# A change to a kernel

A Trainium2 kernel in raw Bass. Each change is traced through the code before it is run; then its result is given, and at the end why.

## The inputs

From the reference program:

~~~python
kernel_name = 'mk_recurrent_d1_jaxref_r8_9545c3'
~~~

The reference program's inputs, by name, type and shape:

~~~text
L0_attn_qkv: float32 [2, 1024, 256]
L0_attn_in_proj: float32 [768, 256]
L0_attn_in_proj_bias: float32 [768]
L0_attn_out_w: float32 [256, 256]
L0_attn_out_b: float32 [256]
L0_attn_alibi_slopes: float32 [16]
L0_ffn_w_norm: float32 [256]
L0_ffn_w_router: float32 [256, 32]
L0_ffn_w_gate: float32 [32, 256, 176]
L0_ffn_w_up: float32 [32, 256, 176]
L0_ffn_w_down: float32 [32, 176, 256]
L0_ffn_sw_gate: float32 [256, 704]
L0_ffn_sw_up: float32 [256, 704]
L0_ffn_sw_down: float32 [704, 256]
L0_ffn_w_shared_gate: float32 [256, 1]
~~~

## The kernel

This version passes the check below. Parts that the changes do not touch are left out, as marked.

~~~python
from contextlib import ExitStack
import concourse.bass as bass
from concourse import mybir
F32 = mybir.dt.float32
F32R = mybir.dt.float32r
BF16 = mybir.dt.bfloat16
I32 = mybir.dt.int32
U32 = mybir.dt.uint32
ALU = mybir.AluOpType
ACT = mybir.ActivationFunctionType
AX_X = mybir.AxisListType.X
P = 128
B, S, D = 2, 1024, 256
T = B * S
NT = T // P
NQ = S // P
KC = D // P
H = 16
DH = D // H
E, TOPK, F, CAP = 32, 4, 176, 128
FE = F // 2
FS = 704
NF = -(-FS // P)
FSZ = [min(P, FS - P * c) for c in range(NF)]
SCALE = float(DH) ** -0.5
FLOOR = 1e-10
MASK = -1e30
LN_SLOPE = -0.6931471805599453 / (1 << 23)
LN_BASE = 0.6931471805599453 * (127 - 0.0430)
LN_EPS, RMS_EPS = 1e-5, 1e-6
UNITS = B * H
SLOTS = 4
SPLIT_ROWS = 6 * DH
SHIFT = SPLIT_ROWS
ROWS = SHIFT + 3 + 12
# ... lines 36 to 43 stand in the diff
    return QK1 + j if b else QK0 + j + (j >= 4)
def step_tile(s):
    return NQ - 1 - s
AHEAD = 2 * NQ
P1_BANK = [0, 2, 0, 2, 0, 1, 0, 2]
P2_BANK = [4, 4, 4, 4, 3, 3, 3, 3]
P2_LATE = [4, 0, 4, 0, 3, 0, 3, 0]
def prob_offset(s):
    return s * (s + 1) // 2 * P
VALUE_BATCH = (range(0, 6), range(6, 8))
def value_order(batch):
    queues = {c: [(s, c) for s in VALUE_BATCH[batch] if step_tile(s) <= NQ - 1 - c] for c in range(4)}
    filled = {c: 0 for c in queues}
    order = []
    while any(queues.values()):
        c = min((c for c in queues if queues[c]), key=lambda c: (filled[c], -c))
        s, _ = queues[c].pop(0)
        filled[c] += 2 if c >= step_tile(s) else 1
        order.append((s, c))
    return order
def build(nc, x, in_proj, in_b, out_w, out_b, slopes, w_norm, w_router, w_gate, w_up, w_down,
          sw_gate, sw_up, sw_down, w_sg, out):
    ctx = ExitStack()
    with ctx:
        def sb(name, shape, dt=F32):
            return ctx.enter_context(nc.sbuf_tensor(name, shape, dt))
        def sem(name):
            return ctx.enter_context(nc.semaphore(name))
# ... lines 72 to 78 left out
        q_alibi = dram("q_alibi", (UNITS, 15, S), BF16)
        k_alibi = dram("k_alibi", (UNITS, 15, S), BF16)
        att_rows = dram("att_rows", (B * D, S))
        XN = sb("XN", [P, NT, D])
        STACKS = sb("STACKS", [P, 2 * SLOTS, S], BF16)
# ... lines 84 to 89 left out
        VS = sb("VS", [P, UNITS, NQ * DH])
        PB = sb("PB", [P, 2, 36 * P])
        pbf = PB[:, :, :].rearrange("p a n -> p (a n)")
        OH = pbf[:, 0:2048].rearrange("p (t k e) -> p t k e", t=NT, k=TOPK)
        PROD = pbf[:, 2048:4096].rearrange("p (t k e) -> p t k e", t=NT, k=TOPK)
# ... lines 95 to 101 left out
        QS = [STACKS[:, r, :] for r in range(SLOTS)]
# ... lines 103 to 105 left out
        WD = [sb(f"WD{r}", [FE, 2, D]) for r in range(SLOTS)]
# ... lines 107 to 121 left out
        IDB = sb("IDB", [P, P], BF16)
# ... lines 123 to 142 left out
        LE = pbf[:, 8448:8960].rearrange("p (t e) -> p t e", e=E)
        W4 = sb("W4", [P, NT, TOPK])
        W4E = sb("W4E", [P, NT, TOPK])
        ZS = sb("ZS", [P, NT])
        ZR = sb("ZR", [P, NT])
        SGE = sb("SGE", [P, NT])
        SG = sb("SG", [P, NT])
        IO32 = sb("IO32", [P, E])
        IDXF = sb("IDXF", [P, NT, TOPK])
# ... lines 152 to 158 stand in the diff
        TS = sb("TS", [P, KC, NT])
        XS = sb("XS", [P, KC, B, NQ])
        XS2 = sb("XS2", [P, KC, B, NQ])
        UL = sb("UL", [P, UNITS, 2])
        NEGM = sb("NEGM", [P, 2, NQ])
        LSUM = sb("LSUM", [P, 2, NQ])
        LNS = sb("LNS", [P, NQ])
# ... lines 166 to 172 stand in the diff
        XET = sb("XET", [P, KC, P])
        IDX = sb("IDX", [P, SLOTS, 4], I32)
        RT = sb("RT", [P, BLK])
        HE = sb("HE", [FE, 2, CAP])
        HS = sb("HS", [P, NF, BLK])
        YE = sb("YE", [P, 2, D])
        ZROW = HS[0:H, 0:2, :].rearrange("p a n -> p (a n)").bitcast(BF16)
        hsf = HS[:, :, :].rearrange("p a n -> p (a n)")
        WN = hsf[:, 512:512 + D]
# ... lines 182 to 184 left out
        RWS = XE[:, 1, :].bitcast(I32).rearrange("p (t k w) -> p t k w", t=NT, k=TOPK)
# ... lines 186 to 188 left out
        PSB = ctx.enter_context(nc.psum_tensor("PSB", [P, 8, 512], F32))
        psf = PSB[:, :, :].rearrange("p a n -> p (a n)")
# ... lines 191 to 234 left out
        exp1_done = sem("exp1_done")
        p2_ready = sem("p2_ready")
        exp2_done = sem("exp2_done")
        clamp_done = sem("clamp_done")
        pv_done = sem("pv_done")
        v_ready = sem("v_ready")
        o_evacuated = sem("o_evacuated")
        o_stored = [sem(f"o_stored{r}") for r in range(SLOTS)]
        seed_ready = sem("seed_ready")
# ... lines 244 to 249 stand in the diff
        tanh_ready = sem("tanh_ready")
        silu_chain = sem("silu_chain")
        silu_done = sem("silu_done")
        block_ready = sem("block_ready")
        scale_ready = sem("scale_ready")
        idx_ready = sem("idx_ready")
        xe_loaded = [sem(f"xe_loaded{r}") for r in range(2)]
        xet_ready = sem("xet_ready")
        ye_ready = sem("ye_ready")
# ... lines 259 to 270 left out
        def bank(n):
            return PSB[:, n % 8, :]
# ... lines 273 to 280 left out
            b, t = 2 * g // NQ, 2 * g % NQ
            return VS[:, b * H:(b + 1) * H, DH * t:DH * (t + 2)].rearrange("p h (a d) -> p a h d", a=2)
        def products_of(n):
            return bank(n).rearrange("p (a h d) -> p a h d", a=2, d=DH)
        def hold(eng, semaphore, count):
            eng.wait_ge(semaphore, count)
            eng.sem_inc(held, 1)
        def unit(it, k, per=1, add=0):
            return it * (SLOTS * per) + (per * k + add)
# ... lines 290 to 306 stand in the diff
                return ye_ready, unit(it, k, 1, 1)
            if task != GU and k % SLOTS == 3:
                return shared_out, turn(it, k, SLOTS, 2, 1 if task == SA else 2)
            return silu_done, silu(it, k, task) + 1
        def phases(eng, phase):
            phase(0, 0, True, True)
            phase(0, 1, False, True)
            with eng.Fori(0, UNITS // SLOTS - 1) as it:
                for k in range(2, SLOTS + 2):
                    phase(it, k, False, True)
            phase(UNITS // SLOTS - 1, 2, False, False)
            phase(UNITS // SLOTS - 1, 3, False, False)
        def is_last(it, k):
            return isinstance(it, int) and unit(it, k) == UNITS - 1
        block = ctx.enter_context(nc.Block())
        @block.sync
        def _(sp):
# ... lines 324 to 345 left out
            sp.dma_start(SWD[0:FSZ[-1], NF - 1, :], sw_down[P * (NF - 1):FS, :]).then_inc(sw_loaded, 16)
# ... lines 347 to 351 left out
            for b in range(B):
                qa = q_alibi[b * H:(b + 1) * H, 3:15].rearrange("h (p r) s -> h p r s", r=4)
                ka = k_alibi[b * H:(b + 1) * H, 3:15].rearrange("h (p r) s -> h p r s", r=4)
                for dst, r, src in ((qa, 0, None), (qa, 2, None), (ka, 1, None), (ka, 3, None),
# ... lines 356 to 358 left out
                    sp.dma_start(dst[:, :, r, :], source).then_inc(alibi_stored, 16)
# ... lines 360 to 381 left out
            def load_operand(t, rows, plan, alibi, u_head, u, semaphore):
                one = rows[:, bass.ds(u_head, DH), :]
                for r, part in enumerate(plan):
                    sp.dma_start(t[r * DH:(r + 1) * DH, :], one[part]).then_inc(semaphore, 16)
                sp.dma_start(t[SHIFT:ROWS, :], alibi[bass.ds(u, 1)].rearrange("a r s -> (a r) s"))\
                    .then_inc(semaphore, 16)
            def load_queries(u_head, u, slot):
                load_operand(QS[slot], q_parts, (0, 1, 2, 0, 1, 0), q_alibi, u_head, u, stack_loaded[slot])
# ... lines 390 to 394 left out
            def load_expert(u, slot):
# ... lines 396 to 399 left out
                sp.dma_start(WD[slot][:, :, :], w_down[bass.ds(u, 1)].rearrange("o (a p) d -> p (o a) d", p=FE))\
# ... lines 401 to 415 left out
            sp.wait_ge(sw_split, 2 * SLOTS)
            for u in range(4):
                load_expert(u, u)
            for r in range(RING):
                sp.wait_ge(split_stored[r], 16 * len(range(r, 16, RING)))
            def phase(it, k):
                hold(sp, p2_ready, unit(it, k, NQ))
                bank_, before = aux(it, k - 1, DN)
                hold(sp, aux_ready[bank_], before + 1)
# ... lines 425 to 430 stand in the diff
                for c in range(4):
                    sp.dma_start(rows[:, c:NQ - c:NQ - 1 - 2 * c, :], OEV[32 * c:32 * c + DH, k % SLOTS, :, :])\
# ... lines 433 to 438 stand in the diff
            def load_attended(b):
# ... lines 440 to 446 stand in the diff
            sp.wait_ge(xe_loaded[(UNITS - 1) % 2], 16 * (UNITS // 2))
            load_attended(0)
            sp.wait_ge(v_ready, UNITS)
            sp.dma_start(X, x_t).then_inc(x_again, 16)
            store_heads(UNITS // SLOTS - 1, 2)
            store_heads(UNITS // SLOTS - 1, 3)
            for r in range(SLOTS):
                sp.wait_ge(o_stored[r], 64 * (UNITS // SLOTS + 1))
            load_attended(1)
            sp.wait_ge(moe_added, 16 * UNITS)
# ... lines 457 to 465 left out
        def _(pe):
# ... lines 467 to 479 left out
            def transpose_rows(base, src_t, ready):
                for g in range(8):
                    o = begin(base + g)
                    pe.wait_ge(ready, 2 * g + 2)
# ... lines 484 to 550 left out
            def pass1(it, k, s):
# ... lines 552 to 562 left out
                q = QS[slot][0:ROWS, i * P:(i + 1) * P]
                for c0 in range(0, w, 512):
                    c1 = min(c0 + 512, w)
                    pe.matmul(psf[:, base + c0:base + c1], q, KS[slot][0:ROWS, c0:c1],
                              start=True, stop=(c1 < w), skip_group_check=True)
                pe.matmul(psf[:, base + i * P:base + w], IDB[:, :], MQ[:, :],
                          start=False, stop=True, skip_group_check=True).then_inc(p1_ready, 1)
            def pass2(it, k, s, ahead):
                j = step_tile(s)
# ... lines 572 to 578 stand in the diff
                    pe.wait_ge(exp2_done, unit(it, k, NQ, s))
                else:
                    pe.wait_ge(exp1_done, UNITS * NQ)
                    pe.wait_ge(exp2_done, unit(it, k, NQ, s - 1))
                w = P * (NQ - j)
                key = KS[slot][0:ROWS, j * P:(j + 1) * P]
                for c0 in range(0, w, 512):
                    c1 = min(c0 + 512, w)
                    pe.matmul(psf[:, base + c0:base + c1], key, QS[slot][0:ROWS, j * P + c0:j * P + c1],
                              start=True, stop=(c0 > 0), skip_group_check=True)
                pe.matmul(psf[:, base:base + P], IDB[:, :], MK[:, :],
                          start=False, stop=True, skip_group_check=True).then_inc(p2_ready, 1)
            def values(it, k, batch):
                par = k % 2
                if batch == 0:
                    pe.wait_ge(o_evacuated, unit(it, k))
                    pe.wait_ge(v_ready, unit(it, k, 1, 1))
                pe.wait_ge(clamp_done, unit(it, k, NQ, VALUE_BATCH[batch][-1] + 1))
                for s, c in value_order(batch):
                    j, far = step_tile(s), NQ - 1 - c
                    probs = PB[:, par, prob_offset(s):prob_offset(s) + (s + 1) * P].rearrange("p (t q) -> p t q", q=P)
                    o = PSB[32 * c:32 * c + 32, O_BANK, 0:2 * P].rearrange("p (t q) -> p t q", q=P)
                    v = VH[:, par, j, :]
                    if c >= j:
                        ins = pe.matmul(o, v, probs[:, c - j:far - j + 1:far - c, :],
                                        start=False, stop=(j == 0), skip_group_check=True)
                    else:
# ... lines 606 to 639 stand in the diff
                for f in range(2):
                    for c in range(KC):
                        ins = pe.matmul(o[0:FE, (2 * part + f) * P:(2 * part + f + 1) * P],
                                        w[:, c, f * FE:(f + 1) * FE], XET[:, c, :],
                                        start=(c == 0), stop=(c == KC - 1))
                if part:
                    ins.then_inc(ready, 1)
            def expert_down(it, k, o, ready):
                slot = k % SLOTS
                pe.wait_ge(silu_done, silu(it, k, GU) + 1)
# ... lines 650 to 661 stand in the diff
                    if ch == 0 and part == 0:
                        pe.wait_ge(block_ready, turn(it, k, SLOTS, 2, 2))
                    high, left = (SWUH, SWUL) if part else (SWGH, SWGL)
                    for c in range(KC):
                        for w, v in ((high, XFH), (high, XFL), (left, XFH)):
                            ins = pe.matmul(o[0:m, part * BLK:(part + 1) * BLK], w[:, c, ch * P:ch * P + m],
                                            v[:, c, :], start=(c == 0 and v is XFH and w is high),
                                            stop=(c == KC - 1 and w is left))
                else:
                    if which == 0 and part == 0:
                        pe.wait_ge(silu_done, silu(it, k, GU))
                    for ch in range(3 * part, 3 * part + 3):
                        m = FSZ[ch]
                        ins = pe.matmul(o[:, 0:D], HS[0:m, ch, which * P:(which + 1) * P], SWD[0:m, ch, :],
                                        start=(ch == 0), stop=(ch == NF - 1))
                if part:
                    ins.then_inc(ready, 1)
# ... lines 679 to 685 stand in the diff
                last = is_last(it, k)
                for s in range(NQ):
# ... lines 688 to 715 stand in the diff
                pe.wait_ge(att_loaded[2 * g // NQ], 16)
                if g == AUX:
                    pe.wait_ge(ye_ready, UNITS)
                    pe.wait_ge(shared_out, 2 * (UNITS // SLOTS))
                for a in range(2):
                    t = 2 * g + a
                    b, tb = t // NQ, t % NQ
                    for c in range(KC):
                        ins = pe.matmul(PSB[:, g, a * D:(a + 1) * D], ATTS[:, c, b, tb * P:(tb + 1) * P],
                                        OWT[:, c, :], start=(c == 0), stop=False)
                    ins = pe.matmul(PSB[:, g, a * D:(a + 1) * D], ONEF[:, :], OBR[:, :], start=False, stop=True)
                ins.then_inc(fin_mm, 1)
        @block.scalar
        def _(act):
            def task(n):
                act.wait_ge(pro_ready[n % 8], n // 8 + 1)
                return bank(n)
            def evacuate(n, dst, src):
                act.activation(dst, src, ACT.Copy).then_inc(pro_free[n % 8], 1)
            act.wait_ge(stat_ready, 1)
            act.activation(NRM[:, 1, :], NRM[:, 0, :], ACT.Sqrt).then_inc(sqrt_ready, 1)
            for m in range(3):
                n = W0 + m
                evacuate(n, WIT[:, :, 2 * m * P:(2 * m + 2) * P].rearrange("p c (a m) -> p a c m", a=2),
                         task(n).rearrange("p (a c m) -> p a c m", a=2, c=KC))
            evacuate(W0 + 3, OWT[:, :, :].rearrange("p c (a m) -> p a c m", a=2),
                     task(W0 + 3).rearrange("p (a c m) -> p a c m", a=2, c=KC))
# ... lines 743 to 751 left out
            def evacuate_rows(base, dst):
                for g in range(8):
                    n = base + g
                    evacuate(n, dst[:, :, 2 * g * P:(2 * g + 2) * P].rearrange("p c (a m) -> p a c m", a=2),
                             task(n).rearrange("p (a c m) -> p a c m", a=2, c=KC))
            evacuate_rows(XF0, XFT)
            for g in range(2):
                n = R0 + g
                evacuate(n, LG[:, 8 * g:8 * g + 8, :],
                         task(n).rearrange("p (t e) -> p t e", e=64)[:, :, 0:E + 1])
# ... lines 762 to 770 left out
            def qk(b):
                for j in range(8):
                    n, i, m = qk_task(b, j), 8 * b + j, j % 4
                    scale = SCALE if m < 2 else 1.0
                    o = task(n)
# ... lines 776 to 791 left out
            for g in range(0, 8, 2):
                task(V0 + g)
                evacuate(V0 + g, values_of(g), products_of(V0 + g))
            o = task(U0)
# ... lines 796 to 798 left out
            def exp1(it, k, s):
# ... lines 800 to 803 left out
                if s == 0 and k >= 2:
                    act.wait_ge(c_parts_ready, unit(it, k, 1, -1))
# ... lines 806 to 809 left out
                if s == 0 and k >= 2:
                    act.wait_ge(pv_done, unit(it, k, 2, -2))
                act.wait_ge(p2_ready, unit(it, k, NQ, s + 1))
                act.activation(PB[:, k % 2, prob_offset(s):prob_offset(s) + (s + 1) * P],
                               psf[:, base:base + (s + 1) * P], ACT.Exp).then_inc(exp2_done, 1)
            def exp_seed(it, k):
                act.wait_ge(seed_ready, unit(it, k, 1, 1))
                act.activation(LEX[:, :], LNS[:, :], ACT.Exp).then_inc(seed_exp, 1)
            def aux_task(it, k, a):
# ... lines 819 to 838 stand in the diff
                    act.activation(dst, o[:, 0:D], ACT.Copy, scale=SGB[:, which:which + 1]).then_inc(shared_out, 1)
            for u in range(2):
                for s in range(NQ):
# ... lines 842 to 849 stand in the diff
                act.activation(YE[:, k % 2, :], o[:, 0:D], ACT.Copy,
# ... lines 851 to 879 stand in the diff
                act.activation(e, XN[:, 2 * g:2 * g + 2, :].rearrange("p a d -> p (a d)"), ACT.Tanh, scale=0.5).then_inc(fin_e, 1)
        @block.vector
        def _(dve):
            link = Link(dve, dve_self)
            def root(stats, n):
                dve.wait_ge(sqrt_ready, n)
                link(dve.reciprocal(stats[:, 2, :], stats[:, 1, :]))
                link(dve.tensor_tensor(stats[:, 3, :], stats[:, 2, :], stats[:, 2, :], ALU.mult))
                link(dve.tensor_tensor(stats[:, 4, :], stats[:, 3, :], stats[:, 0, :], ALU.mult))
# ... lines 889 to 907 left out
            link(dve.tensor_tensor(SLR[:, 0:1], SL[:, :], SLB[:, 0:1], ALU.subtract))
            link(dve.tensor_copy(SLB[:, 1:2], SLR[:, 0:1]))
            link(dve.tensor_tensor(SLR[:, 1:2], SLR[:, 0:1], SLB[:, 1:2], ALU.subtract))
# ... lines 911 to 918 left out
            for t in range(NT):
                dve.tensor_scalar(XN[:, t, :], XN[:, t, :], MV[:, t, 0:1], NRM[:, 5, t:t + 1],
                                  ALU.subtract, ALU.mult).then_inc(xn_ready, 1)
# ... lines 922 to 942 left out
            link(dve.tensor_copy(IDXF[:, :, :], I8[:, :, 0:TOPK]))
# ... lines 944 to 946 left out
            link(dve.tensor_tensor(OH, IO32[:, :].unsqueeze(1).unsqueeze(1).broadcast_to([P, NT, TOPK, E]),
                                   IDXF[:, :, :].unsqueeze(3).broadcast_to([P, NT, TOPK, E]), ALU.is_equal))
# ... lines 949 to 956 left out
            dve.tensor_tensor(LS0[:, :, :], LG[:, :, 0:E], V8[:, :, 0:1].broadcast_to([P, NT, E]), ALU.subtract)\
                .then_inc(router_shifted, 1)
            dve.tensor_tensor(W4[:, :, :], V8[:, :, 0:TOPK], V8[:, :, 0:1].broadcast_to([P, NT, TOPK]),
                              ALU.subtract).then_inc(router_shifted, 1)
# ... lines 961 to 963 left out
            def third_part(i):
                dve.wait_ge(second_ready, i + 1)
                dve.tensor_tensor(SPL[i % RING][:, 2, :], QV[i % RING], SPL[i % RING][:, 1, :], ALU.subtract)\
                    .then_inc(split_ready, 1)
            def qk_split(b):
                for j in range(8):
# ... lines 970 to 972 left out
                    dve.tensor_tensor(QV[i % RING], QV[i % RING], SPL[i % RING][:, 0, :], ALU.subtract).then_inc(rest_ready, 1)
# ... lines 974 to 979 left out
            link(dve.tensor_tensor(RWS[:, :, :, 1].bitcast(F32), W4E[:, :, :],
                                   ZR[:, :].unsqueeze(2).broadcast_to([P, NT, TOPK]), ALU.mult))
# ... lines 982 to 984 left out
            dve.tensor_tensor(PROD, OH, pos.unsqueeze(2).broadcast_to([P, NT, TOPK, E]), ALU.mult)\
                .then_inc(pro_free[POS0 % 8], 1)
            dve.wait_ge(pro_free[POS0 % 8], POS0 // 8 + 1)
            link(dve.tensor_reduce(PK[:, :, :], PROD, AX_X, ALU.add))
            link(dve.tensor_scalar(BAD[:, :, :], PK[:, :, :], float(CAP), float(CAP * E), ALU.is_ge, ALU.mult))
            link(dve.scalar_tensor_tensor(out=DST[:, :, :], in0=PK[:, :, :], scalar=float(E), in1=IDXF[:, :, :],
                                          op0=ALU.mult, op1=ALU.add))
            link(dve.tensor_tensor(DST2[:, :, :], DST[:, :, :], BAD[:, :, :], ALU.add))
            dve.tensor_copy(DI[:, :, :], DST2[:, :, :].rearrange("p t k -> p k t")).then_inc(dest_ready, 1)
# ... lines 994 to 1006 left out
            def row_max(it, k, s):
                i, par = step_tile(s), k % 2
                base = P1_BANK[s] * 512
                dve.wait_ge(p1_ready, unit(it, k, NQ, s + 1))
                if s == 0 and k >= 2:
                    dve.wait_ge(c_parts_ready, unit(it, k, 1, -1))
                dve.tensor_reduce(NEGM[:, par, i:i + 1], psf[:, base:base + (i + 1) * P], AX_X, ALU.max,
                                  negate=True).then_inc(max_ready, 1)
            def clamp(it, k, s):
# ... lines 1016 to 1027 stand in the diff
                if not (isinstance(n, int) and n == 0):
                    dve.wait_ge(silu_done, n)
                dve.wait_ge(tanh_ready, n + 1)
                dve.scalar_tensor_tensor(out=RT[0:rows, :], in0=ET[0:rows, z % 2, :], scalar=1.0,
                                         in1=psum[:, 0:BLK], op0=ALU.add, op1=ALU.mult).then_inc(silu_chain, 1)
# ... lines 1033 to 1039 stand in the diff
                ch = 2 * slot + (0 if task_ == SA else 1)
# ... lines 1041 to 1047 stand in the diff
                dve.wait_ge(o_stored[slot], turn(it, k, SLOTS, 64, 64))
                u = unit(it, k)
                ul = UL[:, u, :] if isinstance(u, int) else UL[:, bass.ds(u, 1), :].rearrange("p o s -> p (o s)")
                dve.tensor_tensor(OEV[:, slot, :, :], PSB[:, O_BANK, 0:2 * P].rearrange("p (t q) -> p t q", q=P),
                                  ul.unsqueeze(2).broadcast_to([P, 2, P]), ALU.add).then_inc(o_evacuated, 1)
# ... lines 1053 to 1083 stand in the diff
                dve.scalar_tensor_tensor(out=zf[:, c], in0=ef[:, c], scalar=1.0, in1=zf[:, c],
                                         op0=ALU.add, op1=ALU.mult).then_inc(fin_gate, 1)
                dve.wait_ge(fin_mm, g + 1)
                dve.wait_ge(fin_gate, g + 1)
                dve.scalar_tensor_tensor(out=ef[:, c], in0=PSB[:, g, :], scalar=0.5, in1=zf[:, c],
                                         op0=ALU.mult, op1=ALU.mult).then_inc(fin_product, 1)
            phases(dve, phase)
            clamp(UNITS // SLOTS - 1, SLOTS - 1, NQ - 1)
            evacuate_heads(UNITS // SLOTS - 1, SLOTS - 1)
            dve.wait_ge(ye_ready, UNITS)
# ... lines 1094 to 1104 left out
        def _(pool):
            link = Link(pool, pool_self)
            link(pool.memset(IDF[:, :], 0.0))
            link(pool.memset(IDB[:, :], 0.0))
# ... lines 1109 to 1116 left out
            pool.affine_select(out=IDB[:, :], in_=IDB[:, :], compare_op=ALU.not_equal, fill=1.0, base=0,
# ... lines 1118 to 1140 left out
            pool.iota(RWS[:, :, :, 0], [[P, NT], [0, TOPK]], base=0, channel_multiplier=1).then_inc(token_ids, 1)
            pool.iota(RWS[:, :, :, 2], [[P, NT], [0, TOPK]], base=0, channel_multiplier=1).then_inc(token_ids, 1)
            pool.memset(RWS[:, :, :, 1], 0).then_inc(token_ids, 1)
            def chain(it, k):
                par = k % 2
                n = unit(it, k)
                lsum, cc = LSUM[:, par, :], CC[:, :]
                t, a = CR[:, 0, :], CR[:, 1, :]
                hold(pool, exp1_done, unit(it, k, NQ, NQ))
                pool.tensor_scalar(LNS[:, :], lsum.bitcast(I32), LN_SLOPE, LN_BASE, ALU.mult, ALU.add)\
# ... lines 1151 to 1157 stand in the diff
                hold(pool, c_chain, unit(it, k, 11, 2))
                pool.tensor_scalar(t, t, -1.0, None, ALU.add).then_inc(c_chain, 1)
                hold(pool, c_chain, unit(it, k, 11, 3))
                pool.tensor_scalar(a, t, -1 / 3, 0.5, ALU.mult, ALU.add).then_inc(c_chain, 1)
                hold(pool, c_chain, unit(it, k, 11, 4))
                pool.tensor_tensor(a, a, t, ALU.mult).then_inc(c_chain, 1)
                hold(pool, c_chain, unit(it, k, 11, 5))
                pool.tensor_scalar(a, a, -1.0, None, ALU.add).then_inc(c_chain, 1)
                hold(pool, c_chain, unit(it, k, 11, 6))
                pool.tensor_tensor(a, a, t, ALU.mult).then_inc(c_chain, 1)
# ... lines 1168 to 1180 stand in the diff
                    a, f0 = r // 2, r % 2 * (FS // 2)
                    w = places[r][:, :, :].rearrange("p a f -> p (a f)")
                    h = high[:, a, f0:f0 + FS // 2]
                    link(pool.tensor_copy(h, w))
                    pool.tensor_tensor(left[:, a, f0:f0 + FS // 2], w, h.bitcast(F32), ALU.subtract)\
                        .then_inc(sw_split, 1)
            pool.wait_ge(dest_ready, 1)
            pool.wait_ge(table_cleared, 16)
            for t in range(NT):
                for kk in range(TOPK):
# ... lines 1191 to 1194 left out
            pool.wait_ge(scattered, 16 * NT * TOPK)
# ... lines 1196 to 1204 left out
            def prepare(it, k):
                slot, par = k % SLOTS, k % 2
                if k >= 2:
                    hold(pool, pv_done, unit(it, k, 2, -2))
# ... lines 1209 to 1213 left out
                hold(pool, idx_ready, unit(it, k, 1, 1))
                if k >= 2:
                    hold(pool, xet_ready, unit(it, k, 1, -1))
# ... lines 1217 to 1220 left out
            def copy_block(it, k):
# ... lines 1222 to 1224 left out
                hold(pool, block_ready, turn(it, k, SLOTS, 2, 1))
                pool.tensor_tensor(XFL[:, :, :], src, XFH[:, :, :].bitcast(F32), ALU.subtract).then_inc(block_ready, 1)
            def copy_scales(it, k):
                if k >= SLOTS:
                    hold(pool, *aux_done(it, k - 1, SB))
                pool.tensor_copy(SGB[:, :], sbuf_cols(SG, turn(it, k, SLOTS, 2), 2)).then_inc(scale_ready, 1)
            def scatter(it, k):
                slot, par = k % SLOTS, k % 2
                hold(pool, ye_ready, unit(it, k, 1, 1))
                if k >= 1:
                    hold(pool, moe_added, unit(it, k, 16))
# ... lines 1236 to 1242 left out
            def phase(it, k, first, ahead):
                last = is_last(it, k)
                if not last:
                    chain(it, k + 1)
                if not first:
                    scatter(it, k - 1)
                if not last:
# ... lines 1250 to 1252 left out
                if k % SLOTS == SLOTS - 1 and not last:
                    b, before = aux(it, k - 1, SB)
                    hold(pool, aux_ready[b], before + 1)
                    copy_block(it, k + 1)
            phases(pool, phase)
            scatter(UNITS // SLOTS - 1, SLOTS - 1)
# ... lines 1259 to 1282 left out
~~~

## The check

Each version is built for the chip and then run in the instruction-level simulator with its race detector on. The run must end, and the outputs must be finite and agree with the reference within bounds. A version can fail by a data race, a semaphore race, a deadlock, NaN or inf, wrong values, a read of memory that it has not written, or a refusal by the build. The simulator fills memory that was never written with NaN and refuses most reads of bytes that still belong to an earlier tile. The race detector takes semaphore waits and drains, with what follows from them, as order. Queue order serves between TensorE's matmuls and transposes, except in the row-tile case below; on another engine it does not order a compute instruction's write after an earlier compute instruction's read, whatever the distance. It also counts as data races, when nothing orders them, two engines on one PSUM bank and 32-partition quadrant, reads included; two matmuls from different row tiles of one tiling mode into one bank and quadrant; and two Pool instructions in which different Q7 cores both read or both write the same 16 partitions, the cores being counted from each operand's start partition. A wait on an engine's compute instruction covers its earlier compute instructions. Most reads of SBUF or PSUM bytes last written under another tensor's name are refused, padding included.

## Change 1, to the kernel above

~~~diff
--- before.py
+++ after.py
@@ -36,8 +36,9 @@
 BLK = 256
 O_BANK, AUX = 5, 6
 PAD = 16
-TR, SA, GU, SB, C, DN = range(6)
-AUX_TASKS = 6
+SA, TR, GU, SB, DN = range(5)
+AUX_TASKS = 5
+C_COL = 256
 W0, XF0, R0, XN0, QK0, POS0, QK1, V0, U0 = 0, 4, 12, 14, 22, 26, 31, 39, 47
 PRO_TASKS = 48
 def qk_task(b, j):
@@ -152,7 +153,7 @@
         PK = sb("PK", [P, NT, TOPK])
         BAD = sb("BAD", [P, NT, TOPK])
         DST = sb("DST", [P, NT, TOPK])
-        DST2 = sb("DST2", [P, NT, TOPK])
+        DST2 = PK
         DI = sb("DI", [P, TOPK, NT], I32)
         TI = sb("TI", [P, E, 4], I32)
         TABS = sb("TABS", [P, E * 4], I32)
@@ -166,7 +167,8 @@
         LEX = sb("LEX", [P, NQ])
         CC = sb("CC", [P, NQ])
         CR = sb("CR", [P, 2, NQ])
-        C3 = sb("C3", [P, NQ, 3], BF16)
+        C3 = sb("C3", [P, 3, NQ], BF16)
+        CT = sb("CT", [3 * NQ, P], BF16)
         VH = sb("VH", [P, 2, NQ, 2 * DH])
         OEV = sb("OEV", [P, SLOTS, 2, P])
         XE = sb("XE", [P, 2, D])
@@ -244,6 +246,8 @@
         seed_exp = sem("seed_exp")
         c_chain = sem("c_chain")
         c_parts_ready = sem("c_parts_ready")
+        c_flipped = sem("c_flipped")
+        c_turned = sem("c_turned")
         c_rows_ready = sem("c_rows_ready")
         aux_ready = [sem(f"aux_ready{b}") for b in range(2)]
         shared_out = sem("shared_out")
@@ -290,17 +294,13 @@
         def turn(it, k, n, per=1, add=0):
             return it * (SLOTS // n * per) + (per * (k // n) + add)
         def aux(it, k, a):
-            n = 1 + AUX_TASKS * k + a
+            n = AUX_TASKS * k + a
             return n % 2, it * (SLOTS * AUX_TASKS // 2) + n // 2
-        def aux_index(task, last):
-            return task - (task > C) if last else task
         def silu_index(k, task):
             return 10 * (k // SLOTS) + 3 * (k % SLOTS) + (0 if k % SLOTS == 3 else {SA: 0, GU: 1, SB: 2}[task])
         def silu(it, k, task):
             return it * 10 + silu_index(k, task)
         def aux_done(it, k, task):
-            if task == C:
-                return c_rows_ready, unit(it, k, 1, 2)
             if task == TR:
                 return xet_ready, unit(it, k, 1, 1)
             if task == DN:
@@ -425,6 +425,13 @@
                 load_stack(unit(it, k, DH, 3 * DH), unit(it, k, 1, 3), (k + 3) % SLOTS)
                 load_expert(unit(it, k, 1, 3), (k + 3) % SLOTS)
                 store_heads(it, k - 1)
+                store_shift(it, k + 1)
+            def store_shift(it, k):
+                hold(sp, c_turned, unit(it, k, 1, 1))
+                rows = QS[k % SLOTS]
+                for a in range(3):
+                    sp.dma_start(rows[SHIFT + a:SHIFT + a + 1, :].rearrange("o (t q) -> o t q", q=P),
+                                 CT[NQ * a:NQ * a + NQ, :]).then_inc(c_rows_ready, 16)
             def store_heads(it, k):
                 hold(sp, o_evacuated, unit(it, k, 1, 1))
                 rows = att_rows[bass.ds(unit(it, k, DH), DH), :].rearrange("d (t q) -> d t q", q=P)
@@ -433,6 +440,8 @@
                         .then_inc(o_stored[k % SLOTS], 16)
             for r in range(SLOTS):
                 sp.sem_inc(o_stored[r], 64)
+            store_shift(0, 0)
+            store_shift(0, 1)
             with sp.Fori(0, UNITS // SLOTS - 1) as it:
                 for k in range(1, SLOTS + 1):
                     phase(it, k)
@@ -440,7 +449,9 @@
                 rows = att_rows[b * D:(b + 1) * D].rearrange("(a p) t -> p a t", p=P)
                 sp.dma_start(ATTS[:, :, b, :], rows).then_inc(att_loaded[b], 16)
             store_heads(UNITS // SLOTS - 1, 0)
+            store_shift(UNITS // SLOTS - 1, 2)
             store_heads(UNITS // SLOTS - 1, 1)
+            store_shift(UNITS // SLOTS - 1, 3)
             for r in range(SLOTS):
                 sp.wait_ge(o_stored[r], 64 * (H // SLOTS + 1))
             sp.wait_ge(p2_ready, (UNITS - 2) * NQ)
@@ -572,7 +583,7 @@
                 slot = k % SLOTS
                 base = (P2_BANK if ahead else P2_LATE)[s] * 512
                 if s == 0:
-                    pe.wait_ge(c_rows_ready, unit(it, k, 1, 1))
+                    pe.wait_ge(c_rows_ready, unit(it, k, 48, 48))
                 if s == 4 and ahead:
                     pe.wait_ge(exp1_done, unit(it, k, NQ, AHEAD + 4))
                 if ahead or (s == 0 and not is_last(it, k)):
@@ -606,34 +617,30 @@
                         ins = pe.matmul(o[:, 1, :], v, probs[:, far - j, :],
                                         start=(far == j), stop=False, skip_group_check=True)
                 ins.then_inc(pv_done, 1)
-            def aux_begin(it, k, task, last=False):
-                order = [t for t in range(AUX_TASKS) if not (last and t == C)]
-                a = order.index(task)
-                if a >= 2:
-                    pe.wait_ge(*aux_done(it, k, order[a - 2]))
+            def aux_begin(it, k, task):
+                if task >= 2:
+                    pe.wait_ge(*aux_done(it, k, task - 2))
                 elif k >= 1:
-                    pe.wait_ge(*aux_done(it, k - 1, C if a == 0 else DN))
-                elif a == 1:
-                    pe.wait_ge(c_rows_ready, 1)
-                b, _ = aux(it, k, a)
+                    pe.wait_ge(*aux_done(it, k - 1, task + AUX_TASKS - 2))
+                b, _ = aux(it, k, task)
                 return PSB[:, AUX + b, :], aux_ready[b]
-            def c_transpose(o, ready, parts_count):
-                pe.wait_ge(c_parts_ready, parts_count)
-                for i in range(NQ):
-                    ins = pe.transpose(o[SHIFT:SHIFT + 3, i * P // 2:(i + 1) * P // 2].bitcast(BF16),
-                                       C3[:, i, :], IDB[:, :])
-                ins.then_inc(ready, 1)
+            def c_transpose(it, k):
+                pe.wait_ge(c_parts_ready, unit(it, k, 1, 1))
+                if k >= 1:
+                    pe.wait_ge(c_turned, unit(it, k))
+                pe.transpose(PSB[0:3 * NQ, O_BANK, C_COL:C_COL + P // 2].bitcast(BF16),
+                             C3[:, :, :].rearrange("p a t -> p (a t)"), IDB[:, :]).then_inc(c_flipped, 1)
             def expert_transpose(it, k, o, ready):
                 pe.wait_ge(xe_loaded[k % 2], turn(it, k, 2, 16, 16))
                 for c in range(KC):
                     ins = pe.transpose(o[:, c * P:(c + 1) * P], XE[:, k % 2, c * P:(c + 1) * P], IDF[:, :])
                 ins.then_inc(ready, 1)
-            def expert_up(it, k, part, last):
+            def expert_up(it, k, part):
                 slot = k % SLOTS
-                b, _ = aux(it, k, aux_index(GU, last))
+                b, _ = aux(it, k, GU)
                 o, ready = PSB[:, AUX + b, :], aux_ready[b]
                 if part == 0:
-                    aux_begin(it, k, GU, last)
+                    aux_begin(it, k, GU)
                     pe.wait_ge(expert_loaded[slot], turn(it, k, SLOTS, 48, 48))
                     pe.wait_ge(xet_ready, unit(it, k, 1, 1))
                 w = WU[slot] if part else WG[slot]
@@ -650,12 +657,12 @@
                 for f in range(2):
                     ins = pe.matmul(o[:, 0:D], HE[:, f, :], WD[slot][:, f, :], start=(f == 0), stop=(f == 1))
                 ins.then_inc(ready, 1)
-            def shared(it, k, task, part, last):
+            def shared(it, k, task, part):
                 slot, which = k % SLOTS, 0 if task == SA else 1
-                b, _ = aux(it, k, aux_index(task, last))
+                b, _ = aux(it, k, task)
                 o, ready = PSB[:, AUX + b, :], aux_ready[b]
                 if part == 0:
-                    aux_begin(it, k, task, last)
+                    aux_begin(it, k, task)
                 if slot < 3:
                     ch = 2 * slot + which
                     m = FSZ[ch]
@@ -679,7 +686,7 @@
             for u in range(2):
                 for s in range(NQ):
                     pass1(0, u, s)
-            c_transpose(PSB[:, AUX, :], aux_ready[0], 1)
+            c_transpose(0, 0)
             pe.wait_ge(sw_loaded, 16 * 10)
             pe.wait_ge(sw_split, 2 * SLOTS)
             def phase(it, k, first, ahead):
@@ -688,28 +695,28 @@
                     if ahead:
                         pass1(it, k + 2, s)
                     if s == 0 and not first:
-                        shared(it, k - 1, SB, 1, False)
+                        shared(it, k - 1, SB, 1)
                     pass2(it, k, s, ahead)
                     if s == 2 and not first:
                         values(it, k - 1, 1)
                     if s == 7:
                         values(it, k, 0)
-                    if s == 1:
-                        if not first:
-                            expert_down(it, k - 1, *aux_begin(it, k - 1, DN))
+                    if s == 1 and not first:
+                        expert_down(it, k - 1, *aux_begin(it, k - 1, DN))
+                    if s in (2, 3):
+                        shared(it, k, SA, s - 2)
+                    if s == 3:
                         expert_transpose(it, k, *aux_begin(it, k, TR))
-                    if s == 7 and not last:
-                        c_transpose(*aux_begin(it, k, C), unit(it, k, 1, 2))
-                    if s in (2, 3):
-                        shared(it, k, SA, s - 2, last)
-                    if s in (4, 5):
-                        expert_up(it, k, s - 4, last)
-                    if s == 6:
-                        shared(it, k, SB, 0, last)
+                    if s == 4 and not last:
+                        c_transpose(it, k + 1)
+                    if s in (5, 6):
+                        expert_up(it, k, s - 5)
+                    if s == 7:
+                        shared(it, k, SB, 0)
             phases(pe, phase)
-            shared(UNITS // SLOTS - 1, SLOTS - 1, SB, 1, True)
+            shared(UNITS // SLOTS - 1, SLOTS - 1, SB, 1)
             values(UNITS // SLOTS - 1, SLOTS - 1, 1)
-            expert_down(UNITS // SLOTS - 1, SLOTS - 1, *aux_begin(UNITS // SLOTS - 1, SLOTS - 1, DN, True))
+            expert_down(UNITS // SLOTS - 1, SLOTS - 1, *aux_begin(UNITS // SLOTS - 1, SLOTS - 1, DN))
             pe.wait_ge(o_evacuated, UNITS)
             pe.wait_ge(exp2_done, UNITS * NQ)
             for g in range(NT // 2):
@@ -819,20 +826,20 @@
                 b, before = aux(it, k, a)
                 act.wait_ge(aux_ready[b], before + 1)
                 return PSB[:, AUX + b, :]
-            def tanh_gate(it, k, a, task_, rows):
+            def tanh_gate(it, k, task_, rows):
                 z = silu_index(k, task_)
-                o = aux_task(it, k, a)
+                o = aux_task(it, k, task_)
                 if z >= 2:
                     act.wait_ge(silu_done, silu(it, k, task_) - 1)
                 act.activation(ET[0:rows, z % 2, :], o[0:rows, 0:BLK], ACT.Tanh, scale=0.5)\
                     .then_inc(tanh_ready, 1)
-            def shared(it, k, a, task_):
+            def shared(it, k, task_):
                 which = 0 if task_ == SA else 1
                 slot = k % SLOTS
                 if slot < 3:
-                    tanh_gate(it, k, a, task_, FSZ[2 * slot + which])
+                    tanh_gate(it, k, task_, FSZ[2 * slot + which])
                 else:
-                    o = aux_task(it, k, a)
+                    o = aux_task(it, k, task_)
                     t = turn(it, k, SLOTS, 2, which)
                     act.wait_ge(scale_ready, turn(it, k, SLOTS, 1, 1))
                     dst = SH[:, t, :] if isinstance(t, int) else SH[:, bass.ds(t, 1), :].rearrange("p o d -> p (o d)")
@@ -842,8 +849,8 @@
                     exp1(0, u, s)
                     if u == 1 and s == 1:
                         exp_seed(0, 0)
-            def weigh(it, k, last):
-                o = aux_task(it, k, aux_index(DN, last))
+            def weigh(it, k):
+                o = aux_task(it, k, DN)
                 act.wait_ge(idx_ready, unit(it, k, 1, 1))
                 if k >= 1:
                     act.wait_ge(ye_free, unit(it, k))
@@ -851,29 +858,27 @@
                                scale=IDX[:, k % SLOTS, 1:2].bitcast(F32)).then_inc(ye_ready, 1)
             def phase(it, k, first, ahead):
                 last = is_last(it, k)
-                ix = lambda t: aux_index(t, last)
                 for s in range(NQ):
                     if s == 0 and not first:
-                        shared(it, k - 1, SB, SB)
-                    if s == 2:
-                        o = aux_task(it, k, ix(TR))
+                        shared(it, k - 1, SB)
+                    if s == 4:
+                        shared(it, k, SA)
+                        o = aux_task(it, k, TR)
                         act.activation(XET[:, :, :].rearrange("p c m -> p (c m)"), o[:, 0:D], ACT.Copy)\
                             .then_inc(xet_ready, 1)
-                    if s == 4:
-                        shared(it, k, ix(SA), SA)
-                    if s == 6:
-                        tanh_gate(it, k, ix(GU), GU, FE)
+                    if s == 7:
+                        tanh_gate(it, k, GU, FE)
                     exp2(it, k, s, ahead)
                     if s == 1:
                         if not first:
-                            weigh(it, k - 1, False)
+                            weigh(it, k - 1)
                         if not last:
                             exp_seed(it, k + 1)
                     if ahead:
                         exp1(it, k + 2, s)
             phases(act, phase)
-            shared(UNITS // SLOTS - 1, SLOTS - 1, aux_index(SB, True), SB)
-            weigh(UNITS // SLOTS - 1, SLOTS - 1, True)
+            shared(UNITS // SLOTS - 1, SLOTS - 1, SB)
+            weigh(UNITS // SLOTS - 1, SLOTS - 1)
             for g in range(NT // 2):
                 act.wait_ge(fin_z, g + 1)
                 e = XFT[:, :, :].rearrange("p c n -> p (c n)")[:, 512 * g:512 * (g + 1)]
@@ -1016,12 +1021,14 @@
                 dve.wait_ge(exp2_done, unit(it, k, NQ, s + 1))
                 p = PB[:, k % 2, prob_offset(s):prob_offset(s) + (s + 1) * P]
                 dve.tensor_scalar(p, p, FLOOR, None, ALU.max).then_inc(clamp_done, 1)
-            def c_rows(it, k, b, count):
-                dve.wait_ge(aux_ready[b], count)
-                dve.tensor_copy(QS[k % SLOTS][SHIFT:SHIFT + 3, :], PSB[SHIFT:SHIFT + 3, AUX + b, :].bitcast(BF16))\
-                    .then_inc(c_rows_ready, 1)
-            def silu_up(it, k, a, task_, dst, rows):
-                b, _ = aux(it, k, a)
+            def turn_shift(it, k):
+                dve.wait_ge(c_flipped, unit(it, k, 1, 1))
+                if k >= 1:
+                    dve.wait_ge(c_rows_ready, unit(it, k, 48))
+                dve.tensor_copy(CT[:, :], PSB[0:3 * NQ, O_BANK, C_COL:C_COL + P // 2].bitcast(BF16))\
+                    .then_inc(c_turned, 1)
+            def silu_up(it, k, task_, dst, rows):
+                b, _ = aux(it, k, task_)
                 z = silu_index(k, task_)
                 n = silu(it, k, task_)
                 psum = PSB[0:rows, AUX + b, :]
@@ -1033,7 +1040,7 @@
                 dve.wait_ge(silu_chain, n + 1)
                 dve.scalar_tensor_tensor(out=dst, in0=RT[0:rows, :], scalar=0.5, in1=psum[:, BLK:2 * BLK],
                                          op0=ALU.mult, op1=ALU.mult).then_inc(silu_done, 1)
-            def shared(it, k, a, task_):
+            def shared(it, k, task_):
                 slot = k % SLOTS
                 if slot == 3:
                     return
@@ -1041,7 +1048,7 @@
                 if ch == 0 and k >= SLOTS:
                     b, before = aux(it, k - 1, SB)
                     dve.wait_ge(aux_ready[b], before + 1)
-                silu_up(it, k, a, task_, HS[0:FSZ[ch], ch, :], FSZ[ch])
+                silu_up(it, k, task_, HS[0:FSZ[ch], ch, :], FSZ[ch])
             def evacuate_heads(it, k):
                 slot = k % SLOTS
                 dve.wait_ge(pv_done, unit(it, k, 2, 2))
@@ -1053,31 +1060,29 @@
             for u in range(2):
                 for s in range(NQ):
                     row_max(0, u, s)
-            c_rows(0, 0, 0, 1)
+            turn_shift(0, 0)
             dve.wait_ge(pro_free[U0 % 8], U0 // 8 + 1)
             def phase(it, k, first, ahead):
                 last = is_last(it, k)
-                ix = lambda t: aux_index(t, last)
                 for s in range(NQ):
                     if s > 0:
                         clamp(it, k, s - 1)
                     if ahead:
                         row_max(it, k + 2, s)
                     if s == 0 and not first:
-                        shared(it, k - 1, SB, SB)
+                        shared(it, k - 1, SB)
                         clamp(it, k - 1, NQ - 1)
                     if s == 4 and not first:
                         evacuate_heads(it, k - 1)
                     if s == 4:
-                        shared(it, k, ix(SA), SA)
-                    if s == 6:
+                        shared(it, k, SA)
+                    if s == 5 and not last:
+                        turn_shift(it, k + 1)
+                    if s == 7:
                         if not first:
                             b, before = aux(it, k - 1, DN)
                             dve.wait_ge(aux_ready[b], before + 1)
-                        silu_up(it, k, ix(GU), GU, HE[:, :, :].rearrange("p f c -> p (f c)"), FE)
-                    if s == 7 and not last:
-                        b, before = aux(it, k, C)
-                        c_rows(it, k + 1, b, before + 1)
+                        silu_up(it, k, GU, HE[:, :, :].rearrange("p f c -> p (f c)"), FE)
             def gated_output(g):
                 c = slice(512 * g, 512 * (g + 1))
                 dve.wait_ge(fin_e, g + 1)
@@ -1151,7 +1156,7 @@
                     .then_inc(seed_ready, 1)
                 hold(pool, seed_ready, n + 1)
                 if not (isinstance(it, int) and unit(it, k) == 0):
-                    hold(pool, c_rows_ready, n)
+                    hold(pool, c_turned, n)
                 pool.tensor_tensor(cc, NEGM[:, par, :], LNS[:, :], ALU.add).then_inc(c_chain, 1)
                 hold(pool, seed_exp, n + 1)
                 pool.tensor_tensor(t, lsum, LEX[:, :], ALU.mult).then_inc(c_chain, 1)
@@ -1168,13 +1173,13 @@
                 hold(pool, c_chain, unit(it, k, 11, 7))
                 pool.tensor_tensor(cc, cc, a, ALU.add).then_inc(c_chain, 1)
                 hold(pool, c_chain, unit(it, k, 11, 8))
-                pool.tensor_copy(C3[:, :, 0], cc).then_inc(c_chain, 1)
+                pool.tensor_copy(C3[:, 0, :], cc).then_inc(c_chain, 1)
                 hold(pool, c_chain, unit(it, k, 11, 9))
-                pool.tensor_tensor(t, cc, C3[:, :, 0], ALU.subtract).then_inc(c_chain, 1)
+                pool.tensor_tensor(t, cc, C3[:, 0, :], ALU.subtract).then_inc(c_chain, 1)
                 hold(pool, c_chain, unit(it, k, 11, 10))
-                pool.tensor_copy(C3[:, :, 1], t).then_inc(c_chain, 1)
+                pool.tensor_copy(C3[:, 1, :], t).then_inc(c_chain, 1)
                 hold(pool, c_chain, unit(it, k, 11, 11))
-                pool.tensor_tensor(C3[:, :, 2], t, C3[:, :, 1], ALU.subtract).then_inc(c_parts_ready, 1)
+                pool.tensor_tensor(C3[:, 2, :], t, C3[:, 1, :], ALU.subtract).then_inc(c_parts_ready, 1)
             pool.wait_ge(sw_loaded, 16 * 10)
             for places, high, left in ((WG, SWGH, SWGL), (WU, SWUH, SWUL)):
                 for r in range(SLOTS):
~~~

### Trace

1. Hunks in the diff's order.
 - Task list: C leaves, leaving SA, TR, GU, SB, DN, with AUX_TASKS 5 and `C_COL = 256`.
 - `DST2 = PK` aliases a router buffer.
 - `C3` becomes [P, 3, NQ]; `CT` [24, P] bf16 is new.
 - Semaphores `c_flipped` and `c_turned` are new.
 - `aux` loses its offset of 1, and `aux_index` and the C case go.
 - SP gains `store_shift`: three DMAs from CT into QS rows 96 to 98, on `c_rows_ready`.
 - pass2 at s=0 waits for 48 per unit.
 - `aux_begin` is simplified; `c_transpose` writes PSB[0:24, O_BANK, 256:320].
 - PE phase order: SA at 2 and 3, TR at 3, c_transpose at 4, GU at 5 and 6, SB at 7.
 - ACT: XET moves to s=4, GU tanh to 7.
 - DVE: `turn_shift` replaces `c_rows`, at s=5; GU moves to 7.
 - Pool: the chain holds on `c_turned`, and C3 indices are swapped.

2. DST2 = PK. PK is read by BAD's and DST's instructions, each wrapped in `link`. The sum then reads DST and BAD and writes PK, and `tensor_copy(DI...)` reads it. The body of Link is left out, but the same wrapper chains every dependency from PK to DI here, and no later reader of the old PK is printed.

3. Shapes of the transpose. Input C3 viewed as [128, 24] bf16 with a 128-wide identity gives [24, 128] bf16. The output is 64 fp32 columns bitcast, which is 128 bf16 elements: unit step, even count, 4-byte aligned. The Trainium skill says such 2-byte transposes land each element at its own address. CT rows 8a to 8a+7 hold part a, one row per query tile, so `rows[...]` viewed as "o (t q)" takes [8, 128] in the right order.

4. Do the cleared bits damage the attention sums? The skill's PSUM page says a 2-byte transpose clears the bank's has_written bits in the quadrants it writes. That is bank 5, quadrant 0. Accumulation of unit k runs from `values(it, k, 0)` at PE s=7 of phase k to `values(it, k - 1, 1)` at s=2 of the next phase. c_transpose is issued at s=4, outside that window. The next group opens for c=0 with s=0, j=7, far=7, so `start=(far == j)` is true and the bits are reset anyway. Values are not harmed in PE order.

5. DVE reading bank 5 in `turn_shift(it, k + 1)` against the matmuls of `values(it, k, 0)`. values waits `clamp_done` for 8k+6, that is clamp(k, 5), issued on DVE at s=6. turn_shift is at s=5, earlier on DVE, and a wait covers earlier instructions. This pair is ordered.

6. Reuse of the transpose's own columns: `pe.wait_ge(c_turned, unit(it, k))`, so transpose of unit u waits for u copies. CT: turn_shift(u) waits `c_rows_ready` 48u, all three DMAs of each earlier unit. C3: the chain for unit n holds `c_turned` n, so the transpose that read C3 has ended. Each closes on its own wait.

7. Bank 5 has another DVE reader. `evacuate_heads` reads `PSB[:, O_BANK, 0:2 * P]`, on all 128 partitions, after `pv_done` 2(k+1). c_transpose writes partitions 0 to 23 of the same bank. Columns differ (0 to 255 against 256 to 319), but the skill states that collision goes by bank and quadrant, whatever the columns. Is there an order between them?
 Phase k=1 by hand. PE: s=2 `values(0, 0, 1)` raises pv_done to 2; s=3 SA and TR; s=4 pass1(3, 4), pass2(1, 4), then c_transpose for unit 2. DVE: s=4 clamp(1, 3), row_max(3, 4), evacuate_heads(0), then SA.
 c_transpose waits c_parts_ready 3 and c_turned 2. c_turned 2 is turn_shift(0, 1), done in phase 0 at s=5, before the evacuation. c_parts_ready 3 comes from Pool's chain(2), whose holds are exp1_done for unit 2 (24), seed_ready, seed_exp 3, c_turned 2 and c_chain. None rests on evacuate_heads(0).

8. Could an earlier PE wait supply that order? pass2(1, 4) waits exp1_done 8+16+4 = 28, exp1 of unit 3 through step 3, and exp2_done 12, exp2 of unit 1 through step 3. The DVE work behind those reaches row_max(3, 3) at most, before s=4. pass1's waits are left out, but evacuate_heads(0) follows row_max(3, 4) on DVE, which needs pass1(3, 4) itself; so pass1(3, 4) cannot wait for the evacuation. TR's aux_begin waits ye_ready 1, from weigh(0) on ACT at s=1; SA's waits silu_done of SB, from DVE s=0. DVE's silu of SA does follow the evacuation, but PE waits for it only in GU's aux_begin at s=5, after c_transpose. The only PE wait on `o_evacuated` in the loop is in values, s=7.
 The opposite order fails too: evacuate_heads(0) waits pv_done 2, raised at PE s=2, and o_stored, neither of which covers the transpose at s=4. The pair is unordered, and it repeats for each k from 1 to 30. Phase 0 has no evacuation, so k=1 is the first.

9. Prologue use of bank 5: task 45 is V0+6, evacuated by ACT before exp1 begins; the first c_transpose needs c_parts_ready 1, after exp1_done 8. Ordered.

10. Hang check. Before its loop SP waits for c_turned 1 and 2; the second needs DVE phase 0 s=5, PE phase 0 s=4 and chain(1). pass2(0, 0) needs c_rows_ready 48, from store_shift(0, 0), which comes first. In phase k SP's store_shift(k+1) follows store_heads(k-1), released at DVE s=4, and itself needs s=5. No cycle shows. Aux parity: 5 tasks per unit, 20 per trip, 10 per bank, so `SLOTS * AUX_TASKS // 2` agrees.

11. QS rows 96 to 98 against pass1's read: store_shift(u) follows c_turned, hence exp1 of unit u and its pass1. Ordered.

12. Weighing. Everything added is ordered except the new transpose in O_BANK against evacuate_heads on DVE: one bank, quadrant 0, TensorE writing and VectorE reading, with no wait either way. The detector judges by order, so this should be reported at unit 2's transpose in phase 1, before any output is compared. Forecast: a data race, as a PSUM bank conflict.

Verdict before the run: it fails with a data race (chance of passing: 6 in 100).

### Result

The version failed with a data race.

~~~text
PsumBankConflict: PSUM bank conflict (core 0): PE WRITE(PSB) and the earlier DVE READ(PSB) both use PSUM bank 5, partitions 0-31, and nothing orders them: the earlier instruction is DVE instruction #247 and engine PE is only synchronized with DVE instructions through #244.
Prior Instruction I-3706 : DVE TensorTensor wait:S[o_stored0]>=64 out=[dt.float32@OEV_set:[[1024, 128], [1, 256]]] in=[dt.float32@PSB_set+2560:[[4096, 128], [1, 256]], dt.float32@UL_set:[[64, 128], [1, 2], [0, 128]]] op=AluOpType.add  update:S[o_evacuated]++1
Current Instruction I-1378 :  PE Matmult wait:S[c_turned]>=2 out=[dt.bfloat16@PSB_set+5632:[[8192, 24], [1, 128]]] in=[dt.bfloat16@IDB_set:[[128, 128], [1, 128]], dt.bfloat16@C3_set:[[24, 128], [1, 24]]] start_tensor_calc=True stop_tensor_calc=True is_transpose=True tile_size=(128, 32) tile_position=(0, 0)  update:S[c_flipped]++1
~~~

## Trying a fix

Steps 7 and 8 found this. DVE #247, incrementing `o_evacuated`, is `evacuate_heads(0)`; PE's transpose behind `c_turned` 2 is unit 2's, and PE knows DVE only through #244. `c_transpose` for unit u must wait for `o_evacuated` u - 1, covering units 0 to u - 2.

~~~diff
--- before.py
+++ after.py
@@ -629,4 +629,6 @@
                 if k >= 1:
                     pe.wait_ge(c_turned, unit(it, k))
+                if k >= 2:
+                    pe.wait_ge(o_evacuated, unit(it, k, 1, -1))
                 pe.transpose(PSB[0:3 * NQ, O_BANK, C_COL:C_COL + P // 2].bitcast(BF16),
                              C3[:, :, :].rearrange("p a t -> p (a t)"), IDB[:, :]).then_inc(c_flipped, 1)
~~~

In phase k the transpose of unit k + 1 now waits for k evacuations. The newest, `evacuate_heads(k - 1)`, needs `values(k - 1, 1)` from s=2 and `row_max(k + 2, 4)`, whose `pass1` precedes the transpose on PE, so no cycle shows. `turn_shift` already waits for `c_flipped`, and the next `values` for a later clamp. The remaining risk is a second fault, in the left-out lines or the moved aux tasks, that the first report hid. Chance of passing: 87 in 100.

The patched version passed the check.

The run confirms that the missing order was between the shift transpose and the earlier evacuation, and it shows no second fault; the patched version was not run on a chip. The one wait cures the fault and keeps the whole change. Issuing the transpose after `expert_up` at s=5 would inherit order from `silu_done`, but not in slot 3, where `shared_out` is awaited.

## Why change 1 failed

The rule comes from the task's check and the Trainium skill's PSUM page: two engines on one bank and 32-partition quadrant must be ordered, reads included, whatever the columns. The old shift transposes used the banks from `AUX` up, never `O_BANK`, which protected the kernel before the change. A run on the chip can go wrong too: the skill measured `PSUM_COLLISION` and wrong reads at disjoint columns of one bank and quadrant when the accesses overlap.

The trace in hindsight. Steps 7 and 8 decided it, and both hold: one bank and quadrant, and no PE wait that reaches the evacuation. Step 8's bound, `row_max(3, 3)`, fits the report, because two DVE instructions, `clamp(1, 3)` and `row_max(3, 4)`, come between it and the evacuation. Step 2 leaned on the left-out body of Link, and step 8 bounded pass1's left-out waits by argument. The first result settled that pair only; the patched version keeps the `DST2` alias and the task parity and passed, so those doubts fall away in the simulator.

To carry over. When a change moves an engine's read or write into a PSUM bank that another engine also uses, find what orders it against every read and write of that engine in the same bank and quadrant, whatever the columns, in phases after the first as well.
